# A change to a kernel

A Trainium2 kernel in Tile for eight cores. Each change is traced through the code before it is run; then its result is given, and at the end why.

## The inputs

From the reference program:

~~~python
kernel_name = 'mk_prb_d1_jaxref_r4_0041d0'
~~~

The reference program's inputs, by name, type and shape, before any split over the cores:

~~~text
L0_attn_x: bfloat16 [4, 2048, 256]
L0_attn_w_q: bfloat16 [256, 256]
L0_attn_w_k: bfloat16 [256, 256]
L0_attn_w_v: bfloat16 [256, 256]
L0_attn_w_o: bfloat16 [256, 256]
L0_ffn_weight: bfloat16 [256, 256]
L0_ffn_bias: bfloat16 [256]
L0_ffn_delta_w: bfloat16 [256, 8]
L0_ffn_delta_act: bfloat16 [1]
~~~

## The kernel

This version passes the check below.

~~~python
import math
import concourse.bass as bass
import concourse.tile as tile
from concourse import mybir
from concourse.libnrt import (
    TRN2_NUM_CORES_PER_NODE,
    PhysicalAddress,
    get_dma_mask_from_physical,
    logical_to_physical_core_id,
)
F32 = mybir.dt.float32
BF16 = mybir.dt.bfloat16
I16 = mybir.dt.int16
I32 = mybir.dt.int32
ALU = mybir.AluOpType
ACTF = mybir.ActivationFunctionType
AX = mybir.AxisListType
N_CORES = 8
HEADS, HD, D = 16, 16, 256
BANK = "bank"
TWO_ONES = 1.0 + 0x3F80 / 2.0**23
TWO_MINUS_ONES = -1.0 - 0xBF80 / 2.0**23
PAYLOAD = 4 * D
SUM_FLOOR = 3e-31
OWN = 1024
NKT = 16
NHG = 4
LN2 = math.log(2.0)
QSCALE = 0.25 * 128.0 / LN2
EXP_SCALE = LN2 / 128.0
MARGIN = 70.0
SHIFTS = (0, 43, 85)
Y_BIAS = 16045.7606
A_CYCLE = (3, 2)
def plan_groups():
    groups = []
    for b in range(8):
        items = [(kt, h) for kt in range(16) for h in range(4)]
        on_dve = [0] * 4
        for i in range(18):
            n = A_CYCLE[i % 2] + (2 if i == 17 else 1)
            chunk, items = items[:n], items[n:]
            dve = []
            while len(dve) < n - A_CYCLE[i % 2]:
                dve.append(min((it for it in chunk if it not in dve), key=lambda it: on_dve[it[1]]))
                on_dve[dve[-1][1]] += 1
            groups.append([b, [it for it in chunk if it not in dve], dve, i == 17])
        assert not items
    return groups
def input_shard_spec():
    return {"L0_attn_x": (("core_a", "core_b"), None, None)}
def kernel(tc, ins, outs):
    nc = tc.nc
    out = outs[0]
    xf = ins["L0_attn_x"][:, :, :].flatten_outer_dims()
    pid = nc.sync.partition_id()
    cst = tc.alloc_tile_pool(name="cst", bufs=1)
    wrk = tc.alloc_tile_pool(name="wrk", bufs=3)
    pp = tc.alloc_tile_pool(name="pp", bufs=8)
    pd = tc.alloc_tile_pool(name="pd", bufs=5)
    pools = [pd, pp, wrk, cst]
    ps = {"early": tc.alloc_tile_pool(name="ps_early", bufs=6, space=bass.MemoryType.PSUM)}
    def misc_ps(shape, dtype=F32):
        if "early" in ps:
            return ps["early"].tile(shape, dtype, tag="m", name="misc")
        return ps["d"].tile(shape, dtype, tag="d", name="misc")
    x_sb = cst.tile([128, 16, D], BF16, name="x_sb")
    own0 = nc.sync.snap((pid % 2) * OWN)
    oth0 = nc.sync.snap(OWN - (pid % 2) * OWN)
    for g in range(4):
        base = own0 if g < 2 else oth0
        rows = xf[bass.ds(base + (g % 2) * 512, 512), :]
        nc.sync.dma_start(
            out=x_sb[:, g * 4 : g * 4 + 4, :],
            in_=rows.rearrange("(t p) d -> p t d", p=128),
        )
    wraw = {}
    for nm in ("w_k", "w_q", "w_v", "w_o"):
        t = cst.tile([128, 2, D], BF16, name=nm)
        (nc.scalar if nm in ("w_k", "w_q") else nc.sync).dma_start(out=t[:], in_=ins["L0_attn_" + nm][:, :].rearrange("(c p) i -> p c i", p=128))
        wraw[nm] = t
    nc.scalar.preload_act_table_set("natural_log_exp_and_others")
    wf_raw = cst.tile([128, 2, D], BF16, name="wf_raw")
    nc.sync.dma_start(out=wf_raw[:], in_=ins["L0_ffn_weight"][:, :].rearrange("(c p) i -> p c i", p=128))
    dwa = cst.tile([128, 17], BF16, name="dwa")
    nc.sync.dma_start(out=dwa[:, 0:16].rearrange("p (c b) -> p c b", c=2),
                      in_=ins["L0_ffn_delta_w"][:, :].rearrange("(c p) i -> p c i", p=128))
    nc.sync.dma_start(out=dwa[:, 16:17],
                      in_=ins["L0_ffn_delta_act"][:].rearrange("(a i) -> a i", a=1).to_broadcast([128, 1]))
    bias_sb = cst.tile([1, D], BF16, name="bias_sb")
    nc.sync.dma_start(out=bias_sb[:], in_=ins["L0_ffn_bias"][:].rearrange("(a i) -> a i", a=1))
    ones_f = cst.tile([128, 128], F32, name="ones_f")
    nc.vector.memset(ones_f[:], 1.0)
    id_f = cst.tile([128, 128], F32, name="id_f")
    ident = cst.tile([128, 128], BF16, name="ident")
    for dst in (ident, id_f):
        nc.gpsimd.affine_select(out=dst[:], in_=ones_f[:], compare_op=ALU.is_equal, fill=0.0, base=0,
                                pattern=[[-1, 128]], channel_multiplier=1)
    eps_t = cst.tile([128, 1], F32, name="eps_t")
    nc.vector.memset(eps_t[:], 1e-5)
    tiny_t = cst.tile([128, 1], F32, name="tiny_t")
    nc.vector.memset(tiny_t[:], 1e-18)
    ones512 = cst.tile([1, 128], BF16, name="ones512")
    zeros = cst.tile([128, 32], BF16, name="zeros")
    v_sb = cst.tile([128, NKT, HEADS, 32], BF16, name="v_sb")
    qts = [cst.tile([128, OWN], BF16, name=f"qt{h}") for h in range(NHG)]
    kts = [cst.tile([128, 2 * OWN], BF16, name=f"kt{h}") for h in range(NHG)]
    head_sum = cst.tile([128, 8], BF16, name="head_sum")
    head_f = cst.tile([128, 8], F32, name="head_f")
    head_rows = cst.tile([128, 2, 16], BF16, name="head_rows")
    nc.vector.memset(head_rows[:], 0.0)
    for hg in range(NHG):
        (nc.vector if hg < 2 else nc.gpsimd).memset(kts[hg][:].bitcast(F32), TWO_MINUS_ONES)
        nc.gpsimd.memset(qts[hg][:].bitcast(F32), 0.0)
    nc.gpsimd.memset(ones512[:], 1.0)
    nc.gpsimd.memset(zeros[:], 0.0)
    v_words = v_sb[:].rearrange("p k h d -> p (k h d)").bitcast(F32).rearrange("p (k d) -> p k d", d=16)
    nc.gpsimd.memset(v_words[:, :, 8:16], TWO_ONES)
    mv = cst.tile([128, 16, 2], F32, name="mv")
    rstd = cst.tile([128, 16], F32, name="rstd")
    nbias = cst.tile([128, 16], F32, name="nbias")
    xt = cst.tile([128, 2, 2048], BF16, name="xt")
    def bn(g):
        sts = []
        for t in range(4 * g, 4 * g + 4):
            sts.append(wrk.tile([128, 6], F32, tag="bn", name="st", bufs=8))
            nc.vector.bn_stats(sts[-1][:], x_sb[:, t, :])
        for t in range(4):
            nc.vector.bn_aggr(mv[:, 4 * g + t, :], sts[t][:])
    xns = {}
    def rstds(g):
        sl = slice(4 * g, 4 * g + 4)
        lnv = wrk.tile([128, 4], F32, tag="lnv", name="lnv")
        nc.scalar.activation(lnv[:], mv[:, sl, 1], ACTF.Ln, bias=eps_t[:])
        nc.scalar.activation(rstd[:, sl], lnv[:], ACTF.Exp, scale=-0.5)
    def normalize(g):
        sl = slice(4 * g, 4 * g + 4)
        nc.vector.scalar_tensor_tensor(nbias[:, sl], mv[:, sl, 0], -1.0, rstd[:, sl], op0=ALU.mult, op1=ALU.mult)
        xns[g] = wrk.tile([128, 4, D], BF16, tag="xn", name="xn_bf", bufs=2)
        for t in range(4 * g, 4 * g + 4):
            eng = nc.vector if t % 4 < 3 else nc.gpsimd
            eng.tensor_scalar(xns[g][:, t - 4 * g, :], x_sb[:, t, :], rstd[:, t : t + 1], nbias[:, t : t + 1],
                              op0=ALU.mult, op1=ALU.add)
    own_rstd = cst.tile([128, 8], F32, name="own_rstd")
    own_nbias = cst.tile([128, 8], F32, name="own_nbias")
    warm_ps = ps["early"].tile([128, 512], F32, tag="warm", name="warm_ps", bufs=1)
    def warm(n):
        for _ in range(n):
            nc.tensor.matmul(warm_ps[:], lhsT=qts[0][:, 0:128], rhs=qts[0][:, 512:1024], start=True, stop=True)
    def put_heads():
        nc.vector.tensor_reduce(head_f[:], id_f[:].rearrange("p (h d) -> p h d", h=8), axis=AX.X, op=ALU.add)
        nc.vector.tensor_copy(head_sum[:], head_f[:])
        for half in range(2):
            nc.vector.tensor_copy(head_rows[:, half, 8 * half : 8 * half + 8], head_f[:])
    def transpose_x(g):
        tp = misc_ps([128, 2, 512], BF16)
        for i in range(4):
            for fc in range(2):
                nc.tensor.transpose(tp[:, fc, i * 128 : (i + 1) * 128],
                                    xns[g][:, i, fc * 128 : (fc + 1) * 128], ident[:])
        nc.scalar.copy(xt[:, :, g * 512 : (g + 1) * 512], tp[:])
    def transpose_w(src):
        tp = misc_ps([128, 2, D], BF16)
        for fc in range(2):
            for c in range(2):
                nc.tensor.transpose(tp[:, fc, c * 128 : (c + 1) * 128], src[:, c, fc * 128 : (fc + 1) * 128], ident[:])
        return tp
    def simple_t(nm):
        t = cst.tile([128, 2, D], BF16, name=nm + "t")
        nc.scalar.copy(t[:], transpose_w(wraw[nm])[:])
        return t
    ktc = cst.tile([128, 2, 2 * OWN], BF16, name="ktc")
    qtc = cst.tile([128, 2, OWN], BF16, name="qtc")
    k2 = ps["early"].tile([128, 16, HEADS], F32, tag="k2", name="k2", bufs=1)
    def proj(w, dst, half, m, scale, eng="act"):
        pt = misc_ps([128, 512])
        sl = slice(m * 512, (m + 1) * 512)
        for fc in range(2):
            nc.tensor.matmul(pt[:], lhsT=w[:, fc, half * 128 : (half + 1) * 128], rhs=xt[:, fc, sl], start=fc == 0,
                             stop=fc == 1)
        if eng == "act":
            nc.scalar.mul(dst[:, half, sl], pt[:], scale)
        else:
            nc.vector.tensor_scalar_mul(dst[:, half, sl], pt[:], scale)
    def squares(src, half, m, eng):
        sq = wrk.tile([128, 512], BF16, tag="sq", name="sq", bufs=4)
        part_of = src[:, half, m * 512 : (m + 1) * 512]
        eng.tensor_mul(sq[:], part_of, part_of)
        return sq
    def norms_k(m, eng):
        sqs = [squares(ktc, half, m, eng) for half in range(2)]
        yield
        for half in range(2):
            for t in range(4):
                nc.tensor.matmul(k2[:, 4 * m + t, 8 * half : 8 * half + 8], lhsT=sqs[half][:, t * 128 : (t + 1) * 128],
                                 rhs=head_sum[:], start=True, stop=True)
        yield
    q_len = cst.tile([16, OWN], F32, name="q_len")
    def norms_q(m, eng):
        sqs = [squares(qtc, half, m, eng) for half in range(2)]
        yield
        ps = misc_ps([16, 512])
        for half in range(2):
            nc.tensor.matmul(ps[:], lhsT=head_rows[:, half, :], rhs=sqs[half][:], start=half == 0, stop=half == 1)
        yield
        row = q_len[:, m * 512 : (m + 1) * 512]
        nc.scalar.activation(row, ps[:], ACTF.Ln, bias=tiny_t[0:16])
        nc.scalar.activation(row, row, ACTF.Exp, scale=0.5)
        yield
    def spread(dst, src, hg, cols):
        for h in range(4):
            lo = 64 * (hg % 2) + 16 * h
            nc.sync.dma_start(out=dst[hg][32 * h : 32 * h + 16, cols], in_=src[lo : lo + 16, hg // 2, cols])
    srow = cst.tile([16, OWN], BF16, name="srow")
    k_len = cst.tile([16, 1], F32, name="k_len")
    def k_longest():
        kmx = cst.tile([128, HEADS], F32, name="kmx")
        nc.vector.tensor_reduce(kmx[:], k2[:].rearrange("p t h -> p h t"), axis=AX.X, op=ALU.max)
        tp = misc_ps([16, 128])
        nc.tensor.transpose(tp[:], kmx[:], id_f[:])
        yield
        nc.vector.tensor_reduce(k_len[:], tp[:], axis=AX.X, op=ALU.max)
        nc.scalar.activation(k_len[:], k_len[:], ACTF.Ln, bias=tiny_t[0:16])
        nc.scalar.activation(k_len[:], k_len[:], ACTF.Exp, scale=0.5)
        yield
    def put_shifts(qb):
        sl = slice(qb * 512, (qb + 1) * 512)
        for hg in range(NHG):
            nc.sync.dma_start(out=qts[hg][16:128:32, sl], in_=srow[4 * hg : 4 * hg + 4, sl])
    def shifts(qb):
        sl = slice(qb * 512, (qb + 1) * 512)
        nc.vector.tensor_scalar(srow[:, sl], q_len[:, sl], k_len[:], -4.0 * MARGIN * QSCALE, op0=ALU.mult, op1=ALU.add)
        put_shifts(qb)
    def proj_v(k2, eng):
        pt = misc_ps([128, 2, D])
        for i in range(2):
            kt = 2 * k2 + i
            for fc in range(2):
                nc.tensor.matmul(pt[:, i, :], lhsT=xt[:, fc, kt * 128 : (kt + 1) * 128], rhs=wvt[:, fc, :],
                                 start=fc == 0, stop=fc == 1)
        src = pt[:].rearrange("p k (h d) -> p (k h) d", h=HEADS)
        dst = v_sb[:, 2 * k2 : 2 * k2 + 2, :, 0:16].rearrange("p k h d -> p (k h) d")
        if eng == "act":
            nc.scalar.copy(dst, src)
        else:
            nc.vector.tensor_copy(dst, src)
    groups = plan_groups()
    d_items = sorted({it for g in groups for it in g[2]})
    v_x = cst.tile([128, len(d_items), 2, NHG, 32], BF16, name="v_x")
    def scaled_v(n):
        kt, h = d_items[n]
        for z in range(2):
            nc.gpsimd.tensor_scalar(v_x[:, n, z, :, :], v_sb[:, kt, h:HEADS:4, :],
                                    2.0 ** (-SHIFTS[z + 1] / 128.0), 0.0, op0=ALU.mult, op1=ALU.add)
    every = cst.tile([128, N_CORES, PAYLOAD], BF16, name="every")
    scaled = every[:].rearrange("p r c -> p (r c)").bitcast(F32)
    wft = cst.tile([128, 2, D], BF16, name="wft")
    xq_t = cst.tile([128, 2, OWN], BF16, name="xq_t")
    fac = cst.tile([128, 17], F32, name="fac")
    amax = cst.tile([128, 5, 16], F32, name="amax")
    sc = cst.tile([128, 5, 16], F32, name="sc")
    inv = cst.tile([128, 5, 16], F32, name="inv")
    n_u = 2 * D
    def factors():
        a = cst.tile([128, 17], F32, name="fac_t")
        nc.vector.tensor_scalar(a[:], dwa[:], 8.0, -8.0, op0=ALU.min, op1=ALU.max)
        nc.scalar.activation(a[:], a[:], ACTF.Exp, scale=8.0)
        yield
        nc.vector.tensor_scalar_add(a[:], a[:], 1.0)
        nc.vector.reciprocal(a[:], a[:])
        nc.vector.tensor_scalar(a[:], a[:], -LN2, 0.5 * LN2, op0=ALU.mult, op1=ALU.add)
        nc.scalar.activation(fac[:], a[:], ACTF.Exp)
        yield
    def unit(u):
        return scaled[:, u * n_u : (u + 1) * n_u]
    def blocks3(ap):
        return ap.rearrange("p (b k) -> p b k", k=32)
    wf3 = wf_raw[:].rearrange("p c (b k) -> p (c b) k", k=32)
    def ffn_scales():
        nc.vector.tensor_reduce(amax[:, 4, :], wf3, axis=AX.X, op=ALU.max, apply_absolute_value=True)
        for u in range(4):
            for i in range(2):
                t = 2 * u + i
                nc.gpsimd.tensor_scalar(unit(u)[:, i * D : (i + 1) * D], x_sb[:, t, :], own_rstd[:, t : t + 1],
                                        own_nbias[:, t : t + 1], op0=ALU.mult, op1=ALU.add)
            yield 3
            nc.vector.tensor_reduce(amax[:, u, :], blocks3(unit(u)), axis=AX.X, op=ALU.max, apply_absolute_value=True)
            yield
        nc.vector.tensor_scalar_max(amax[:], amax[:], 1e-30)
        yield
        nc.vector.tensor_single_scalar(amax[:].bitcast(I32), amax[:].bitcast(I32), 0x7F800000, op=ALU.bitwise_and)
        yield
        nc.vector.tensor_scalar_mul(sc[:], amax[:], 0.25)
        yield
        nc.vector.tensor_mul(sc[:, 4, :], sc[:, 4, :], fac[:, 0:16])
        yield
        nc.vector.reciprocal(inv[:], sc[:])
        yield
        nc.vector.tensor_scalar(inv[:, 0:4, :], inv[:, 0:4, :], ifac[:], 0.0, op0=ALU.mult, op1=ALU.add)
        yield
        nc.vector.tensor_scalar_mul(sc[:, 4, :], sc[:, 4, :], fac[:, 16:17])
        yield
    def ffn_unit(u):
        xs = unit(u)
        nc.gpsimd.tensor_mul(blocks3(xs), wf3 if u == 4 else blocks3(xs),
                             inv[:, u, :].unsqueeze(2).to_broadcast([128, 16, 32]))
        yield 3
        nc.vector.tensor_scalar(xs, xs, 6.0, -6.0, op0=ALU.min, op1=ALU.max)
        yield
        mg = wrk.tile([128, n_u], I32, tag="mg", name="mg", bufs=2)
        nc.vector.tensor_single_scalar(mg[:], xs.bitcast(I32), 0x7F800000, op=ALU.bitwise_and)
        yield
        nc.vector.tensor_scalar(mg[:].bitcast(F32), mg[:].bitcast(F32), 1.0, 1.5 * 2.0**22, op0=ALU.max, op1=ALU.mult)
        nc.gpsimd.tensor_add(xs, xs, mg[:].bitcast(F32))
        yield 2
        nc.gpsimd.tensor_sub(xs, xs, mg[:].bitcast(F32))
        yield
        xq = wrk.tile([128, 2, D], BF16, tag="xq", name="xq", bufs=2)
        nc.gpsimd.tensor_mul(blocks3(xq[:].rearrange("p c d -> p (c d)")), blocks3(xs),
                             sc[:, u, :].unsqueeze(2).to_broadcast([128, 16, 32]))
        yield 3
        yield BANK
        dst = wft[:] if u == 4 else xq_t[:, :, u * n_u // 2 : (u + 1) * n_u // 2]
        nc.vector.tensor_copy(dst, transpose_w(xq)[:])
        yield
    E = mybir.EngineType
    region = tc.manual_schedule(engines={E.PE, E.Activation, E.DVE})
    region.__enter__()
    pool, dve = nc.gpsimd, nc.vector
    nk = [norms_k(0, pool), norms_k(1, pool), norms_k(2, dve), norms_k(3, dve)]
    nq = [norms_q(0, pool), norms_q(1, dve)]
    bn(0)
    rstds(0)
    bn(1)
    warm(5)
    wkf = simple_t("w_k")
    wqf = simple_t("w_q")
    normalize(0)
    rstds(1)
    bn(2)
    wvt = simple_t("w_v")
    warm(8)
    transpose_x(0)
    normalize(1)
    for half in range(2):
        proj(wkf, ktc, half, 0, 1.0)
    next(nk[0])
    warm(2)
    rstds(2)
    bn(3)
    transpose_x(1)
    proj_v(0, "act")
    normalize(2)
    rstds(3)
    for half in range(2):
        proj(wkf, ktc, half, 1, 1.0)
    next(nk[1])
    transpose_x(2)
    normalize(3)
    for dst, src in ((own_rstd, rstd), (own_nbias, nbias)):
        nc.vector.tensor_copy(dst[:], src[:, 0:8])
    put_heads()
    proj_v(1, "dve")
    transpose_x(3)
    next(nk[0])
    for half in range(2):
        proj(wkf, ktc, half, 2, 1.0, "dve")
    for half in range(2):
        proj(wqf, qtc, half, 0, QSCALE)
    next(nq[0])
    spread(qts, qtc, 0, slice(0, 512))
    next(nk[1])
    for half in range(2):
        proj(wkf, ktc, half, 3, 1.0)
    spread(kts, ktc, 0, slice(0, 2 * OWN))
    next(nk[2])
    proj_v(2, "dve")
    next(nk[2])
    next(nk[3])
    next(nq[0])
    for half in range(2):
        proj(wqf, qtc, half, 1, QSCALE)
    next(nq[0])
    next(nk[3])
    kl = k_longest()
    next(kl)
    proj_v(3, "dve")
    next(kl)
    proj_v(4, "dve")
    shifts(0)
    spread(qts, qtc, 1, slice(0, OWN))
    spread(kts, ktc, 1, slice(0, 2 * OWN))
    next(nq[1])
    proj_v(5, "act")
    next(nq[1])
    fa = factors()
    next(fa)
    proj_v(6, "dve")
    proj_v(7, "act")
    next(nq[1])
    next(fa)
    ifac = cst.tile([128, 1], F32, name="ifac")
    nc.vector.reciprocal(ifac[:], fac[:, 16:17])
    for hg in range(2, NHG):
        spread(qts, qtc, hg, slice(0, OWN))
        spread(kts, ktc, hg, slice(0, 2 * OWN))
    spread(qts, qtc, 0, slice(512, OWN))
    wot = cst.tile([128, 2, D], BF16, name="w_ot")
    for n in range(len(d_items)):
        scaled_v(n)
    ps.pop("early").release()
    ps["a"] = tc.alloc_tile_pool(name="ps_a", bufs=1, space=bass.MemoryType.PSUM)
    ps["d"] = tc.alloc_tile_pool(name="ps_d", bufs=2, space=bass.MemoryType.PSUM)
    ps["o"] = tc.alloc_tile_pool(name="ps_o", bufs=1, space=bass.MemoryType.PSUM)
    pools[:0] = [ps["o"], ps["d"], ps["a"]]
    recips = cst.tile([128, 8, 4, 4], F32, name="recips")
    lsum = cst.tile([128, 8, 4, 4], F32, name="lsum")
    attn = [cst.tile([128, 4, D], BF16, name=f"attn{qb}") for qb in range(2)]
    a_ps, d_ps = {}, {}
    o_tiles = {}
    pv_queue = []
    pv_state = {"blk": 0, "done": 0}
    d_state = {"y": None, "items": []}
    def qk(ps_ap, b, kt, h):
        qb, hg = b // NHG, b % NHG
        r = slice(32 * h, 32 * h + 32)
        nc.tensor.matmul(ps_ap, lhsT=kts[hg][r, kt * 128 : (kt + 1) * 128],
                         rhs=qts[hg][r, qb * 512 : (qb + 1) * 512], start=True, stop=True)
    def emit_qk(g, again=0):
        b, ah, dh, _ = groups[g]
        t = ps["a"].tile([128, A_CYCLE[g % 2], 512], F32, tag=f"a{g % 2}", name="s_a")
        a_ps[g] = t
        for _ in range(1 + again):
            for i, (kt, h) in enumerate(ah):
                qk(t[:, i, :], b, kt, h)
        d_ps[g] = []
        for kt, h in dh:
            d_ps[g].append(ps["d"].tile([128, 512], F32, tag="d", name="s_d"))
            qk(d_ps[g][-1][:], b, kt, h)
    def flush_d(g, b):
        y, its = d_state["y"], d_state["items"]
        if not its:
            return
        hg, n = b % NHG, len(its)
        nc.vector.tensor_single_scalar(y[1][:, 0:n, :], y[0][:, 0:n, :], SHIFTS[1], op=ALU.add)
        nc.gpsimd.tensor_scalar(y[2][:, 0:n, :], y[0][:, 0:n, :], 1.0, float(SHIFTS[2]), op0=ALU.mult, op1=ALU.add)
        for z, lag in enumerate((1, 2, 5 if b < 7 else 3)):
            for k, (kt, h) in enumerate(its):
                v = v_sb[:, kt, 4 * hg + h, :] if z == 0 else v_x[:, d_items.index((kt, h)), z - 1, hg, :]
                pv_queue.append((g + lag, b, h, v, y[z][:, k, :].bitcast(BF16)))
        d_state["items"] = []
    def emit_d(g):
        b, _, dh, last = groups[g]
        for it, t in zip(dh, d_ps.pop(g)):
            if not d_state["items"]:
                d_state["y"] = [pd.tile([128, 2, 512], I16, tag=f"y{z}", name=f"y{z}") for z in range(3)]
            n = len(d_state["items"])
            d_state["items"].append(it)
            nc.vector.tensor_scalar(d_state["y"][0][:, n, :], t[:], Y_BIAS, 0.0, op0=ALU.add, op1=ALU.max)
            if len(d_state["items"]) == 2:
                flush_d(g, b)
        if last:
            flush_d(g, b)
    def emit_exp(g):
        b, ah, _, _ = groups[g]
        hg, n = b % NHG, len(ah)
        pt = pp.tile([128, n, 512], BF16, tag=f"p{A_CYCLE[g % 2]}", name="pt", bufs=4)
        nc.scalar.activation(pt[:], a_ps.pop(g)[:, 0:n, :], ACTF.Exp, scale=EXP_SCALE)
        for i, (kt, h) in enumerate(ah):
            pv_queue.append((g + 1, b, h, v_sb[:, kt, 4 * hg + h, :], pt[:, i, :]))
    def pv_total(b, h):
        return NKT + 2 * sum(it[1] == h for g in groups if g[0] == b for it in g[2])
    def emit_pv(g, limit, pad):
        b = pv_state["blk"]
        if b not in o_tiles:
            o_tiles[b] = [ps["o"].tile([128, 512], F32, tag="o", name="o_acc"), [0] * 4]
        o, done = o_tiles[b]
        ready = [[x for x in pv_queue if x[0] <= g and x[1] == b and x[2] == h] for h in range(4)]
        left = [pv_total(b, h) - done[h] for h in range(4)]
        finishing = all(len(ready[h]) == left[h] for h in range(4))
        n = max(left) if finishing else min(limit, min(len(r) for r in ready))
        if not finishing:
            n = min([n] + [x - 1 for x in left])
        for k in range(n):
            for h in range(4):
                if k >= len(ready[h]):
                    continue
                x = ready[h][k]
                pv_queue.remove(x)
                done[h] += 1
                nc.tensor.matmul(o[32 * h : 32 * h + 32, :], lhsT=x[3], rhs=x[4], start=done[h] == 1,
                                 stop=done[h] == pv_total(b, h))
        if not finishing:
            for k in range(limit - n if pad and min(done) > 0 else 0):
                for h in range(4):
                    nc.tensor.matmul(o[32 * h : 32 * h + 32, :], lhsT=zeros[:], rhs=xt[:, 0, 0:512], start=False, stop=False)
            return False
        pv_state["blk"] = b + 1
        return True
    def norm_copy(b):
        osb = wrk.tile([128, 512], BF16, tag="osb", name="osb", bufs=2)
        nc.vector.tensor_copy(osb[:], o_tiles[b][0][:])
        return osb
    def norm_rest(b, osb):
        qb, hg = b // NHG, b % NHG
        del o_tiles[b]
        nt = misc_ps([128, 4, 4, 17])
        pick = ident[:].rearrange("p (h d) -> p h d", h=4)[:, :, 0:17]
        for c in range(4):
            nc.tensor.matmul(nt[:, c, :, :], lhsT=osb[:, c * 128 : (c + 1) * 128], rhs=pick, start=True, stop=True)
        nc.vector.tensor_scalar_max(lsum[:, b, :, :], nt[:, :, :, 16], 1e-36)
        nc.vector.reciprocal(recips[:, b, :, :], lsum[:, b, :, :])
        nc.vector.tensor_mul(
            attn[qb][:, :, 4 * hg * HD : (4 * hg + 4) * HD].rearrange("p c (a b) -> p c a b", a=4),
            nt[:, :, :, 0:16], recips[:, b, :, :].unsqueeze(3).to_broadcast([128, 4, 4, 16]))
    mine = [cst.tile([128, PAYLOAD], BF16, name=f"mine{qb}") for qb in range(2)]
    low_mine = cst.tile([128, 8], BF16, name="low_mine")
    low_all = cst.tile([128, N_CORES, 8], BF16, name="low_all")
    nc.gpsimd.memset(low_mine[:], 1.0)
    out_v = out[:, :, :].flatten_outer_dims().rearrange("(r q c p) d -> q p r c d", r=N_CORES, q=2, c=4, p=128)
    part = cst.tile([128, 8, D], F32, name="part")
    def ffn_part(t):
        ps = misc_ps([128, D])
        for fc in range(2):
            nc.tensor.matmul(ps[:], lhsT=xq_t[:, fc, t * 128 : (t + 1) * 128], rhs=wft[:, fc, :], start=fc == 0, stop=False)
        nc.tensor.matmul(ps[:], lhsT=ones512[:], rhs=bias_sb[:], start=False, stop=True)
        nc.vector.tensor_add(part[:, t, :], ps[:], x_sb[:, t, :])
    def out_tiles(qb):
        tp = misc_ps([128, 4, 2, 128], BF16)
        for c in range(4):
            for fc in range(2):
                nc.tensor.transpose(tp[:, c, fc, :], attn[qb][:, c, fc * 128 : (fc + 1) * 128], ident[:])
        at = wrk.tile([128, 4, 2, 128], BF16, tag="at", name="at", bufs=2)
        nc.vector.tensor_copy(at[:], tp[:])
        yield 2
        for c2 in range(2):
            yield BANK
            ps = misc_ps([128, 2, D])
            for i in range(2):
                for fc in range(2):
                    nc.tensor.matmul(ps[:, i, :], lhsT=at[:, 2 * c2 + i, fc, :], rhs=wot[:, fc, :], start=fc == 0,
                                     stop=fc == 1)
            nc.vector.tensor_add(rows(qb, c2), ps[:], part[:, 4 * qb + 2 * c2 : 4 * qb + 2 * c2 + 2, :])
            yield 2
    def rows(qb, c2):
        return mine[qb][:, 2 * c2 * D : 2 * (c2 + 1) * D].rearrange("p (c d) -> p c d", c=2)
    def out_start():
        tp = misc_ps([128, 4, 2, 128], BF16)
        for c in range(4):
            nc.tensor.transpose(tp[:, c, 0, :], attn[1][:, c, 0:128], ident[:])
            nc.tensor.transpose(tp[0:64, c, 1, :], attn[1][:, c, 128:192], ident[:])
        at = wrk.tile([128, 4, 2, 128], BF16, tag="at", name="at", bufs=2)
        nc.vector.tensor_copy(at[:, :, 0, :], tp[:, :, 0, :])
        nc.vector.tensor_copy(at[0:64, :, 1, :], tp[0:64, :, 1, :])
        yield 2
        for c2 in range(2):
            yield BANK
            ps = misc_ps([128, 2, D])
            for i in range(2):
                c = 2 * c2 + i
                nc.tensor.matmul(ps[:, i, :], lhsT=at[:, c, 0, :], rhs=wot[:, 0, :], start=True, stop=False)
                nc.tensor.matmul(ps[:, i, :], lhsT=at[0:64, c, 1, :], rhs=wot[0:64, 1, :], start=False, stop=True)
            two = part[:, 4 + 2 * c2 : 6 + 2 * c2, :]
            nc.vector.tensor_add(two, two, ps[:])
            yield 2
    def out_end():
        tp = misc_ps([128, 4, 128], BF16)
        for c in range(4):
            nc.tensor.transpose(tp[:, c, :], attn[1][:, c, 128:256], ident[:])
        at = wrk.tile([128, 4, 128], BF16, tag="at2", name="at2", bufs=1)
        nc.vector.tensor_copy(at[64:128, :, :], tp[64:128, :, :])
        for c2 in range(2):
            ps = misc_ps([128, 2, D])
            for i in range(2):
                nc.tensor.matmul(ps[:, i, :], lhsT=at[64:128, 2 * c2 + i, :], rhs=wot[64:128, 1, :], start=True, stop=True)
            nc.vector.tensor_add(rows(1, c2), ps[:], part[:, 4 + 2 * c2 : 6 + 2 * c2, :])
    def send(qb):
        with tc.collective(replica_groups=[list(range(N_CORES))], shared_outs=[every[:]], sems=2) as cc:
            halves = (slice(0, 2 * D), slice(2 * D, PAYLOAD))
            incs = [cc.remote_dma_broadcast_einops(every[:, :, half], mine[qb][:, half], remote_sem=recv,
                                                   repeat="R p f -> S p R f")
                    for half, recv in zip(halves, cc.sems)]
            for c2 in range(2):
                cc.wait_inc(cc.sems[c2], incs[c2], acquire=[every[:, :, halves[c2]]])
                for c in (2 * c2, 2 * c2 + 1):
                    nc.sync.dma_start(out=out_v[qb][:, :, c, :], in_=every[:, :, c * D : (c + 1) * D])
    def send_to_first():
        halves = (slice(0, 2 * D), slice(2 * D, 4 * D))
        node = TRN2_NUM_CORES_PER_NODE
        routes = []
        for parity in range(2):
            phys = [logical_to_physical_core_id(k, parity) for k in range(node)]
            routes.append({phys[k]: (k % N_CORES, phys[k - k % N_CORES]) for k in range(node)})
        alike = routes[0] == routes[1]
        with tc.collective(replica_groups=[list(range(N_CORES))], shared_outs=[every[:], low_all[:]], sems=3) as cc:
            inc = cc.remote_dma_broadcast_einops(low_all[:], low_mine[:], remote_sem=cc.sems[2], repeat="R p f -> S p R f")
            for arm in tc.SwitchCoreId([mybir.EngineType.Pool, mybir.EngineType.SP], n=node if alike else 4 * node):
                route = routes[arm.node_id_4 & 1]
                rank, first = route[arm.pa.phys]
                if rank > 0:
                    pa = PhysicalAddress.from_phys(first)
                    mask = get_dma_mask_from_physical(arm.pa.phys, first)
                    for half, sem in zip(halves, cc.sems):
                        cc.remote_dma(every[:, rank, half], mine[1][:, half], remote_sem=sem, pid=pa.pnc,
                                      routing_id=arm.pa.rid, dma_engine_mask=mask)
                else:
                    nc.sync.dma_start(out=out_v[1][:, 0, :, :], in_=mine[1][:].rearrange("p (c d) -> p c d", c=4))
                    peers = [ph for ph, (rk, to) in route.items() if to == first and rk > 0]
                    total = sum(get_dma_mask_from_physical(ph, first).bit_count() for ph in peers)
                    for c2 in range(2):
                        cc.wait_inc(cc.sems[c2], total, acquire=[every[:, :, halves[c2]]])
                        for c in (2 * c2, 2 * c2 + 1):
                            nc.sync.dma_start(out=out_v[1][:, 1:, c, :], in_=every[:, 1:, c * D : (c + 1) * D])
            cc.wait_inc(cc.sems[2], inc, acquire=[low_all[:]])
    norm_done = [False]
    norm_blocks = [0]
    sent = [False]
    def side_early():
        yield 6
        shifts(1)
        yield BANK, 4
        nc.vector.tensor_copy(wot[:], transpose_w(wraw["w_o"])[:])
        yield
    def side_ffn():
        yield 4
        yield from ffn_scales()
        chains.append([side_units(0, 2, 4), None, 0])
        yield from side_units(1, 3)
        while len(chains) > 1:
            yield
        for t in range(8):
            yield BANK
            ffn_part(t)
            yield 2
        while not norm_done[0]:
            yield
        yield BANK
        yield from out_tiles(0)
        send(0)
        sent[0] = True
        while norm_blocks[0] < 7:
            yield
        yield BANK
        yield from out_start()
    def side_units(*us):
        for u in us:
            yield from ffn_unit(u)
    chains = [[side_early(), None, 0], [side_ffn(), None, 0]]
    def side_ready(g, bank):
        for c in chains:
            if g >= c[2] and (bank or c[1] != BANK):
                return c
        return None
    def side_step(g, bank):
        for i, c in enumerate(chains):
            if g >= c[2] and (bank or c[1] != BANK):
                chains.append(chains.pop(i))
                try:
                    c[1] = next(c[0])
                except StopIteration:
                    chains.remove(c)
                    return
                c[2] = g + c[1] if isinstance(c[1], int) else g + 1
                return
    ng = len(groups)
    if True:
        emit_qk(0)
        emit_d(0)
        finished = None
        for g in range(ng + 8):
            if g < ng:
                emit_exp(g)
            if g + 1 < ng:
                emit_qk(g + 1, 1 if g < 4 or (finished is not None and finished[2] == g - 1) else 0)
                emit_d(g + 1)
            bank = g + 1 >= ng or len(groups[g + 1][2]) < 2
            if finished is not None and finished[2] < g - 1 and bank:
                norm_rest(*finished[:2])
                norm_blocks[0] += 1
                norm_done[0] = norm_blocks[0] >= NHG
                finished = None
                bank = False
            side = side_ready(g, bank)
            if pv_state["blk"] < 2 * NHG and emit_pv(g, 2, side is None or side[1] != BANK):
                blk = pv_state["blk"] - 1
                finished = (blk, norm_copy(blk), g)
            if g < ng:
                side_step(g, bank)
        assert not pv_queue and finished is None and sent[0]
        for _ in chains[0][0] if chains else ():
            pass
        nc.vector.tensor_reduce(low_mine[:, 0:1], lsum[:].rearrange("p b c h -> p (b c h)"), axis=AX.X, op=ALU.min)
        out_end()
    region.__exit__(None, None, None)
    send_to_first()
    low = wrk.tile([128, 1], F32, tag="low", name="low")
    nc.vector.tensor_reduce(low[:], low_all[:, :, 0], axis=AX.X, op=ALU.min)
    low_t = misc_ps([1, 128])
    nc.tensor.transpose(low_t[:], low[:], id_f[:])
    low1 = wrk.tile([1, 1], F32, tag="low1", name="low1")
    nc.vector.tensor_reduce(low1[:], low_t[:], axis=AX.X, op=ALU.min)
    redo = cst.tile([1, 1], I32, name="redo")
    nc.vector.tensor_single_scalar(redo[:], low1[:], SUM_FLOOR, op=ALU.is_lt)
    redo_v = nc.values_load(redo[0:1, 0:1], min_val=0, max_val=1)
    def again():
        mx = cst.tile([128, 8, HEADS, 2], F32, name="mx")
        for c in range(8):
            for head in range(HEADS):
                hg, h = head // 4, head % 4
                r = slice(32 * h, 32 * h + 32)
                for i, n in enumerate((3, 1)):
                    t = ps["a"].tile([128, A_CYCLE[i], 512], F32, tag=f"a{i}", name="s_m")
                    for k in range(n):
                        ks = slice((3 * i + k) * 512, (3 * i + k + 1) * 512)
                        nc.tensor.matmul(t[:, k, :], lhsT=qts[hg][r, c * 128 : (c + 1) * 128], rhs=kts[hg][r, ks],
                                         start=True, stop=True)
                    nc.vector.tensor_reduce(mx[:, c, head, i : i + 1], t[:, 0:n, :], axis=AX.XY, op=ALU.max)
        mx1 = cst.tile([128, 8, HEADS], F32, name="mx1")
        nc.vector.tensor_max(mx1[:], mx[:, :, :, 0], mx[:, :, :, 1])
        for qb in range(2):
            tp = misc_ps([16, 512])
            for t in range(4):
                nc.tensor.transpose(tp[:, t * 128 : (t + 1) * 128], mx1[:, 4 * qb + t, :], id_f[:])
            sl = slice(qb * 512, (qb + 1) * 512)
            nc.vector.tensor_add(srow[:, sl], srow[:, sl], tp[:])
            put_shifts(qb)
        for b in range(2 * NHG):
            qb, hg = b // NHG, b % NHG
            o_tiles[b] = [ps["o"].tile([128, 512], F32, tag="o", name="o_acc"), None]
            for kt in range(NKT):
                for i, heads in enumerate(((0, 1), (2, 3))):
                    t = ps["a"].tile([128, A_CYCLE[i], 512], F32, tag=f"a{i}", name="s_a")
                    for k, h in enumerate(heads):
                        qk(t[:, k, :], b, kt, h)
                    pt = pp.tile([128, A_CYCLE[i], 512], BF16, tag=f"p{A_CYCLE[i]}", name="pt", bufs=4)
                    nc.scalar.activation(pt[:, 0:2, :], t[:, 0:2, :], ACTF.Exp, scale=EXP_SCALE)
                    for k, h in enumerate(heads):
                        nc.tensor.matmul(o_tiles[b][0][32 * h : 32 * h + 32, :], lhsT=v_sb[:, kt, 4 * hg + h, :],
                                         rhs=pt[:, k, :], start=kt == 0, stop=kt == NKT - 1)
            norm_rest(b, norm_copy(b))
        for qb in range(2):
            if qb == 1:
                for t in range(4, 8):
                    ffn_part(t)
            for _ in out_tiles(qb):
                pass
            send(qb)
    with tc.If(redo_v != 0):
        again()
    for pl in pools:
        pl.release()
~~~

## The check

Each version is built for the chip and then run in the instruction-level simulator with its race detector on. The run must end, and the outputs must be finite and agree with the reference within bounds. A version can fail by a data race, a semaphore race, a deadlock, NaN or inf, wrong values, a read of memory that it has not written, or a refusal by the build. The simulator fills memory that was never written with NaN and refuses most reads of bytes that still belong to an earlier tile. Tile gives a tile its slot at its first write; tiles of one tag take their slots in the order in which the code first writes them, while other ready work may be reordered; a deadlock over slots is found when the kernel is built.

## Change 1, to the kernel above

~~~diff
--- before.py
+++ after.py
@@ -138,7 +138,7 @@
         nc.vector.scalar_tensor_tensor(nbias[:, sl], mv[:, sl, 0], -1.0, rstd[:, sl], op0=ALU.mult, op1=ALU.mult)
         xns[g] = wrk.tile([128, 4, D], BF16, tag="xn", name="xn_bf", bufs=2)
         for t in range(4 * g, 4 * g + 4):
-            eng = nc.vector if t % 4 < 3 else nc.gpsimd
+            eng = nc.gpsimd if t in (3, 7) else nc.vector
             eng.tensor_scalar(xns[g][:, t - 4 * g, :], x_sb[:, t, :], rstd[:, t : t + 1], nbias[:, t : t + 1],
                               op0=ALU.mult, op1=ALU.add)
     own_rstd = cst.tile([128, 8], F32, name="own_rstd")
@@ -182,13 +182,13 @@
             nc.scalar.mul(dst[:, half, sl], pt[:], scale)
         else:
             nc.vector.tensor_scalar_mul(dst[:, half, sl], pt[:], scale)
-    def squares(src, half, m, eng):
+    def squares(src, half, m):
         sq = wrk.tile([128, 512], BF16, tag="sq", name="sq", bufs=4)
         part_of = src[:, half, m * 512 : (m + 1) * 512]
-        eng.tensor_mul(sq[:], part_of, part_of)
+        nc.vector.tensor_mul(sq[:], part_of, part_of)
         return sq
-    def norms_k(m, eng):
-        sqs = [squares(ktc, half, m, eng) for half in range(2)]
+    def norms_k(m):
+        sqs = [squares(ktc, half, m) for half in range(2)]
         yield
         for half in range(2):
             for t in range(4):
@@ -196,8 +196,8 @@
                                  rhs=head_sum[:], start=True, stop=True)
         yield
     q_len = cst.tile([16, OWN], F32, name="q_len")
-    def norms_q(m, eng):
-        sqs = [squares(qtc, half, m, eng) for half in range(2)]
+    def norms_q(m):
+        sqs = [squares(qtc, half, m) for half in range(2)]
         yield
         ps = misc_ps([16, 512])
         for half in range(2):
@@ -326,9 +326,8 @@
     E = mybir.EngineType
     region = tc.manual_schedule(engines={E.PE, E.Activation, E.DVE})
     region.__enter__()
-    pool, dve = nc.gpsimd, nc.vector
-    nk = [norms_k(0, pool), norms_k(1, pool), norms_k(2, dve), norms_k(3, dve)]
-    nq = [norms_q(0, pool), norms_q(1, dve)]
+    nk = [norms_k(m) for m in range(4)]
+    nq = [norms_q(m) for m in range(2)]
     bn(0)
     rstds(0)
     bn(1)
@@ -338,65 +337,64 @@
     normalize(0)
     rstds(1)
     bn(2)
+    warm(10)
     wvt = simple_t("w_v")
-    warm(8)
     transpose_x(0)
     normalize(1)
+    rstds(2)
     for half in range(2):
         proj(wkf, ktc, half, 0, 1.0)
-    next(nk[0])
-    warm(2)
-    rstds(2)
+    proj_v(0, "act")
     bn(3)
     transpose_x(1)
-    proj_v(0, "act")
     normalize(2)
     rstds(3)
     for half in range(2):
         proj(wkf, ktc, half, 1, 1.0)
-    next(nk[1])
     transpose_x(2)
     normalize(3)
     for dst, src in ((own_rstd, rstd), (own_nbias, nbias)):
         nc.vector.tensor_copy(dst[:], src[:, 0:8])
     put_heads()
-    proj_v(1, "dve")
+    next(nk[0])
     transpose_x(3)
     next(nk[0])
     for half in range(2):
         proj(wkf, ktc, half, 2, 1.0, "dve")
     for half in range(2):
         proj(wqf, qtc, half, 0, QSCALE)
-    next(nq[0])
+    next(nk[1])
     spread(qts, qtc, 0, slice(0, 512))
-    next(nk[1])
     for half in range(2):
         proj(wkf, ktc, half, 3, 1.0)
+    next(nk[1])
     spread(kts, ktc, 0, slice(0, 2 * OWN))
     next(nk[2])
-    proj_v(2, "dve")
+    next(nq[0])
     next(nk[2])
+    next(nq[0])
     next(nk[3])
-    next(nq[0])
-    for half in range(2):
-        proj(wqf, qtc, half, 1, QSCALE)
-    next(nq[0])
     next(nk[3])
     kl = k_longest()
     next(kl)
-    proj_v(3, "dve")
+    proj_v(1, "dve")
+    next(nq[0])
     next(kl)
+    proj_v(2, "dve")
+    shifts(0)
+    spread(qts, qtc, 1, slice(0, 512))
+    spread(kts, ktc, 1, slice(0, 2 * OWN))
+    for half in range(2):
+        proj(wqf, qtc, half, 1, QSCALE)
+    proj_v(3, "act")
     proj_v(4, "dve")
-    shifts(0)
-    spread(qts, qtc, 1, slice(0, OWN))
-    spread(kts, ktc, 1, slice(0, 2 * OWN))
     next(nq[1])
     proj_v(5, "act")
     next(nq[1])
+    proj_v(6, "dve")
+    proj_v(7, "act")
     fa = factors()
     next(fa)
-    proj_v(6, "dve")
-    proj_v(7, "act")
     next(nq[1])
     next(fa)
     ifac = cst.tile([128, 1], F32, name="ifac")
@@ -404,7 +402,8 @@
     for hg in range(2, NHG):
         spread(qts, qtc, hg, slice(0, OWN))
         spread(kts, ktc, hg, slice(0, 2 * OWN))
-    spread(qts, qtc, 0, slice(512, OWN))
+    for hg in range(2):
+        spread(qts, qtc, hg, slice(512, OWN))
     wot = cst.tile([128, 2, D], BF16, name="w_ot")
     for n in range(len(d_items)):
         scaled_v(n)
~~~

### Trace

1. The diff, hunk by hunk.
 - `normalize`: only t = 3 and 7 stay on GpSimd, while 11 and 15 move to VectorE. Tag "xn", 2 slots, is unchanged.
 - `squares`, `norms_k`, `norms_q`: the engine argument goes, and every square runs on VectorE. Tag "sq", 4 slots.
 - `pool, dve` is removed; `nk` and `nq` are built without engines.
 - The prologue is reordered: `warm(8)` and `warm(2)` become one `warm(10)` before `wvt`; `rstds(2)`, most of `proj_v(0)` to `proj_v(7)`, the `nk`/`nq` steps, `shifts(0)`, the second `wqf` projection and `factors` move. Tags "m" (6 PSUM slots), "k2" and "warm" (one each).
 - `spread(qts, qtc, 1, ...)` is split: columns 0 to 511 early, 512 to 1023 in a final loop over hg = 0, 1.

2. Names and operands. Does any remaining line use `pool` or `dve` as an engine? `plan_groups` has its own local list `dve`, `proj` and `proj_v` compare strings, and `flush_d` names `nc.gpsimd` itself. `nk = [norms_k(m) for m in range(4)]` matches the new signature. The new VectorE work is `tensor_mul` on bf16 SBUF with one AP twice, so both inputs start in partition 0, and `tensor_scalar` with two F32 [128,1] scalars, a pair the Trainium skill requires to share a dtype. Both are legal.

3. Generator steps. `norms_k` has two yields and `norms_q` three. Counting `next` calls: nk[0] after `put_heads` and after `transpose_x(3)`; nk[1] before and after the m = 3 projection; nk[2] twice around `next(nq[0])`; nk[3] twice. nq[0]: three, the third after `proj_v(1)`. nq[1]: after `proj_v(4)`, after `proj_v(5)`, and after the first `next(fa)`. `kl` and `fa` take two each. No step is lost and no StopIteration occurs.

4. Data before use in the norms. nk[0] squares `ktc` m = 0, projected earlier; its matmuls read `head_sum`, written by `put_heads()` just above. nk[1] squares m = 1, projected before `transpose_x(2)`. nk[2] follows the m = 2 "dve" projection, and nk[3] follows m = 3. nq[0] squares `qtc` m = 0 after that projection; nq[1] comes after the relocated m = 1 projection. `k_longest` reduces all of `k2`: columns 4m to 4m+3 for m = 0..3 are written by the four second steps, the last being the `next(nk[3])` directly above `kl = k_longest()`. All producers precede it.

5. Does `shifts(0)` find its two inputs? `q_len[:, 0:512]` is written by the third `next(nq[0])`, and `k_len` by the second `next(kl)`; both stand above `shifts(0)`. `shifts(1)` runs in `side_early`, after the third `next(nq[1])`. So neither half of `srow` is computed from unwritten bytes.

6. Slots of "sq". First writes: nk[0] takes slots 0, 1; nk[1] 2, 3; nk[2] 0, 1; nq[0] 2, 3; nk[3] 0, 1; nq[1] 2, 3. The reuse by nk[2] needs nk[0]'s matmuls, issued after `transpose_x(3)`; PE reaches them without nk[2]. nq[0] needs nk[1]'s matmuls, which come before `next(nk[2])`. nk[3] needs nk[2]'s matmuls, which sit two lines above. Every release is traced before the write that wants it, so no wait points forward.

7. Slots of "xn". normalize(2) reuses the slot of group 0, read by `transpose_x(0)`; normalize(3) reuses that of group 1, read by `transpose_x(1)`. Both transposes are earlier in PE's order. Could the three ordered streams wait in a ring? ACT: rstds(0), two weight copies, rstds(1), wvt copy, xt(0) copy, rstds(2), K copies, V copy, xt(1) copy, rstds(3). DVE: bn(0), bn(1), normalize(0), bn(2), normalize(1), bn(3), normalize(2). rstds(2) needs bn(2), which stands before normalize(1) on DVE; normalize(1) needs rstds(1), ahead of it on ACT. rstds(3) needs bn(3), which waits for nothing on ACT beyond what is already listed. Each edge goes from an earlier traced line to a later one. Tag "bn" has 8 slots; group 2 reuses group 0's, freed by its `bn_aggr` on the same engine, and tag "lnv" with 3 slots is freed by each Exp.

8. PSUM "m", six slots. The longest-held tiles are those of `norms_q`. nq[0]'s tile is written, then `kl`'s transpose and `proj_v(1)` allocate two more, then ACT reads it. nq[1]'s is followed by `proj_v(6)` and `proj_v(7)`, then read. At most three are held around these points, far from a sixth allocation that would wait on a later reader. `kl`'s tile is held over one `proj_v`. Bank count remains 6 + 1 + 1 = 8. A bank conflict between two engines on one tile would need an unordered pair, and each reader here follows its matmuls through a tile dependency.

9. Does `start=True` in `k2` damage anything? The Trainium skill's PSUM page states that first_mm clears the status bits of the whole bank, not data. Every `k2` matmul is a complete one-instruction group, so interleaving with other banks' groups cannot lose a partial sum. In `proj_v`, each i finishes its two fc matmuls before the next i starts.

10. The projection of V: indices 0,1,2,3,4,5,6,7 each appear once. `proj_v(0)` needs `xt` columns 0 to 255 and `wvt`, both earlier. `proj_v(7)` needs columns up to 2047, ready from `transpose_x(3)`. `scaled_v` stays after all eight.

11. Coverage of `qts`. hg 0: 0:512 early, 512: late. hg 1: the same. hg 2 and 3: whole. The early hg 1 spread reads only `qtc` columns 0:512, so the later m = 1 projection is no hazard; the late pieces follow that projection. Rows 32h to 32h+15 are the spread's, and row 32h+16 is the shift's, so `put_shifts` and the spreads do not overlap. The `kts` spreads for hg 0 and 1 come after the m = 3 projection. No column stays at the memset zero.

12. `warm(10)` reads `qts[0]` after its memset and before the first spread, writing only `warm_ps`, which nothing reads. `factors` reads `dwa`, loaded at the start; `ifac` follows its second step.

13. Weighing. No fault was found. The riskiest new access is nq[0]'s squares on VectorE reusing "sq" slots 2, 3, closed by the `next(nk[1])` matmuls placed before `next(nk[2])`. The arithmetic is the same apart from which engine does some products. The forecast is a pass, with residual risk in the builder's scheduling of GpSimd and the DMA queue beside the ordered region.

Verdict before the run: it passes the check (chance of passing: 93 in 100).

### Result

The version passed the check.

## Why change 1 passed

A near version read memory that it had not written, or went out of bounds:

~~~text
concourse.bass_interp.WorkerFailure: Worker process crashed during simulation: 1 (exit code 1), 2 (exit code 1), 3 (exit code 1), 4 (exit code 1), 5 (exit code 1), 6 (exit code 1), 7 (exit code 1), 8 (exit code 1)
Worker 1 raised RuntimeError: Attempt to read data for sbuf tensor qtc_176 (id: 40) accessed memory that's partially uninitialized
(The other workers' errors are in this exception's `raised`, and on stderr.)
~~~

From that version to this one:

~~~diff
--- before.py
+++ after.py
@@ -383,5 +383,5 @@
     proj_v(2, "dve")
     shifts(0)
-    spread(qts, qtc, 1, slice(0, OWN))
+    spread(qts, qtc, 1, slice(0, 512))
     spread(kts, ktc, 1, slice(0, 2 * OWN))
     for half in range(2):
@@ -403,5 +403,6 @@
         spread(qts, qtc, hg, slice(0, OWN))
         spread(kts, ktc, hg, slice(0, 2 * OWN))
-    spread(qts, qtc, 0, slice(512, OWN))
+    for hg in range(2):
+        spread(qts, qtc, hg, slice(512, OWN))
     wot = cst.tile([128, 2, D], BF16, name="w_ot")
     for n in range(len(d_items)):
~~~

The easiest place to break is the second q projection, `proj(wqf, qtc, half, 1, QSCALE)`, now moved below the first hg 1 spreads. It alone writes columns 512 to 1023 of `qtc`.

In the near version `spread(qts, qtc, 1, slice(0, OWN))` stood above it, so its DMAs read all 1024 columns while only 0 to 511 had a writer. A write traced later cannot be the producer of an earlier read. The simulator refused: "sbuf tensor qtc_176 (id: 40) accessed memory that's partially uninitialized". The message names the tensor, not the reading instruction; hg 1 is the only spread that the two versions time differently.

Here `spread(qts, qtc, 1, slice(0, 512))` reads only what the m = 0 projection wrote, and `for hg in range(2): spread(qts, qtc, hg, slice(512, OWN))` carries the rest after the m = 1 projection. Both halves of hg 0 and hg 1 therefore reach `qts`.

In the kernel before the change the full-width hg 1 spread was safe because the m = 1 projection stood above `k_longest()`, ahead of that spread. The deciding rule comes from the code and the message: bytes that a DMA copies out of an SBUF tile need a writer traced before the read.

On a chip. No chip run of this version is shown, and a pass in the simulator leaves that open.

The trace in hindsight. The forecast was right. Step 11 decided it: it saw that "The early hg 1 spread reads only `qtc` columns 0:512" and that the late pieces follow the m = 1 projection. The near run confirms that this was the live risk, and that widening the early slice breaks the kernel. Step 13 ranked the "sq" slot reuse as riskiest; the pass settles that doubt and the residual one about builder scheduling for this simulator. The recounted generator steps, slots and banks agree with the code. None rested on left-out lines.

To carry over. When a projection is moved below copies of its output, compare each copy's column slice with the columns already written at that point, and check that a later copy delivers the remainder.
